# A change to a kernel

A Trainium2 kernel in raw Bass. Each change is traced through the code before it is run; then its result is given, and at the end why.

## The inputs

From the reference program:

~~~python
kernel_name = 'mk_vit_tower_cls_d2_tok_img1024_r4_02f7ba'
~~~

The reference program's inputs, by name, type and shape:

~~~text
x: float32 [64, 64, 64, 3]
cls_tok: float32 [1, 1, 256]
L0_tok_W: float32 [768, 256]
L0_attn_W_qkv: float32 [768, 256]
L0_attn_b_qkv: float32 [768]
L0_attn_W_out: float32 [256, 256]
L0_attn_b_out: float32 [256]
L0_ffn_in_proj_w: float32 [768, 256]
L0_ffn_in_proj_b: float32 [768]
L0_ffn_out_proj_w: float32 [256, 256]
L0_ffn_out_proj_b: float32 [256]
L0_ffn_gate_w: float32 [8, 256]
L0_ffn_gate_b: float32 [8]
L0_ffn_expert_w: float32 [8, 256, 256]
L0_ffn_expert_b: float32 [8, 256]
L0_ffn_ln1_w: float32 [256]
L0_ffn_ln1_b: float32 [256]
L0_ffn_ln2_w: float32 [256]
L0_ffn_ln2_b: float32 [256]
L1_attn_w_gate: float32 [256, 4]
L1_attn_w_q: float32 [256, 128]
L1_attn_w_k: float32 [4, 256, 128]
L1_attn_w_v: float32 [4, 256, 256]
L1_attn_w_gk1: float32 [4, 256, 16]
L1_attn_w_gk2: float32 [4, 16, 128]
L1_attn_b_gk: float32 [4, 128]
L1_attn_w_ks: float32 [256, 128]
L1_attn_w_vs: float32 [256, 256]
L1_attn_w_gk1s: float32 [256, 16]
L1_attn_w_gk2s: float32 [16, 128]
L1_attn_b_gks: float32 [128]
L1_attn_w_g: float32 [256, 256]
L1_attn_w_o: float32 [256, 256]
L1_attn_norm_w: float32 [64]
L1_ffn_Wr: float32 [256, 8]
L1_ffn_Wg: float32 [8, 256, 512]
L1_ffn_Wu: float32 [8, 256, 512]
L1_ffn_Wd: float32 [8, 512, 256]
L1_ffn_Sg: float32 [256, 512]
L1_ffn_Su: float32 [256, 512]
L1_ffn_Sd: float32 [512, 256]
~~~

## The kernel

This version passes the check below. Parts that the changes do not touch are left out, as marked.

~~~python
from contextlib import ExitStack
import concourse.bass as bass
from concourse import mybir
F32 = mybir.dt.float32
BF16 = mybir.dt.bfloat16
U32 = mybir.dt.uint32
ALU = mybir.AluOpType
ACT = mybir.ActivationFunctionType
AX = mybir.AxisListType
B, PATCHES, S = 64, 16, 17
E = 256
KC = E // 128
FEAT = 768
FC = FEAT // 128
SEQS = 7
TOK = SEQS * S
GROUPS = -(-B // SEQS)
PAIRS = GROUPS // 2
H0, D0 = 16, 16
NE0 = 8
H1, DK, DV = 4, 32, 64
MEM, CAP, LOW = 4, 9, 16
SLOT = 64
PAIRM = MEM // 2
NE1, FF = 8, 512
EPS = 1e-5
FAR = -1e30
GATE_NORM = 16.0
QSCALE1 = float(DK) ** -0.5
DM = MEM * CAP * SLOT
DALL = DM + S * TOK
TILES = (2 * B * S + NE1 * 127) // 128
FULL = -(-B * S // 128)
EW = 2 * KC * FF + (FF // 128) * E
PACKS = {
# ... lines 36 to 49 left out
PACKS["route"] = [("turner", 128), ("tri", TOK), ("ones", TOK), ("eight", NE1), ("valid", GROUPS), ("step_g", NE1 * GROUPS), ("step_e", NE1),
                  ("fills", FULL), ("tile_no", TILES)]
WIDTH = {k: sum(w for _, w in v) for k, v in PACKS.items()}
def view(ap, off, *dims):
    return bass.AP(ap.tensor, ap.offset + off, [list(ap.ap[0])] + [list(d) for d in dims])
class Steps:
    def __init__(self, eng, sem):
        self.eng, self.sem = eng, sem
        self.n, self.last = 0, {0: 0, 1: 0}
    def mark(self, ins, u):
        ins.then_inc(self.sem, 1)
        self.n += 1
        self.last[u] = self.n
    def wait(self, u):
        self.eng.wait_ge(self.sem, self.last[u])
    def end(self):
        self.eng.wait_ge(self.sem, self.n)
        self.eng.sem_clear(self.sem)
def tower_kernel(nc, xp_d, packs_d, masks_d, experts_d, x_d, xs_d, y_d, out_d):
    with ExitStack() as ctx, ExitStack() as phase1:
        def keep(name, shape, dt=F32):
            return ctx.enter_context(nc.sbuf_tensor(name, shape, dt))
        def sb(name, shape, dt=F32):
            return phase1.enter_context(nc.sbuf_tensor(name, shape, dt))
        def sem(name):
            return ctx.enter_context(nc.semaphore(name))
        PS = [ctx.enter_context(nc.psum_tensor(f"ps{u}", [128, 4, 512], F32)) for u in (0, 1)]
# ... lines 77 to 80 left out
        C = {}
# ... lines 82 to 91 left out
        def two(name, shape, dt=F32):
            return [sb(f"{name}{u}", shape, dt) for u in (0, 1)]
        xp = two("patches", [128, FC * TOK])
        h = two("h", [128, E])
        xn = two("xn", [128, E])
        xa = two("xa", [128, E])
        hb = two("hb", [128, E])
# ... lines 99 to 121 left out
        U = two("area", [128, DALL])
        SC = H0 * TOK
# ... lines 124 to 131 left out
        NZ = MEM * SLOT + TOK
# ... lines 133 to 135 left out
        OH = [U[u][:, 1024:1280] for u in (0, 1)]
# ... lines 137 to 147 left out
        hmT = [U[u][:, 2560:2560 + 4 * TOK] for u in (0, 1)]
        x_landed = [sem(f"x_landed{u}") for u in (0, 1)]
        tok_used = [sem(f"tok_used{u}") for u in (0, 1)]
        done = [sem(f"done{u}") for u in (0, 1)]
        landed = {k: sem(f"landed_{k}") for k in [*PACKS, "masks"]}
        out_stored = sem("out_stored")
        x_stored = [sem(f"x_stored{u}") for u in (0, 1)]
        cleared = sem("rows_cleared")
        dve_step, act_step, pool_step, pool_ready = sem("dve_step"), sem("act_step"), sem("pool_step"), sem("pool_ready")
        (stats, rstd_ready, norm, turned, turn_copied, qkv, qk_copied, km_ready, v_copied, scores, shifted,
         exped, p_turned, pt_act, pt_dve, av, attended, res_ready, projected, gate, logits, softmaxed,
         roped, experts, exp_read, c_ready, c_turned, c_copied, bias_ready, affine, g_prod, sh_prod, vs_prod,
         sh_copied, g_exped, routed, counted, onehot, weighted, gathered, xg_copied, oh_turned, oh_copied,
         z1_prod, z1_copied, qm_prod, qm_copied, vm_prod, z2_prod, zabs, lned, exponents, dexped, mem_prod,
         sh_pairs, a_prod, a_spread, om_prod, om_copied, o_prod, gated, gw_ready, up_prod, ff_exped, inner_ready,
         inner_turned, inner_copied, rms_ms, rms_ready, xf_norm) = (sem(n) for n in (
            "stats", "rstd_ready", "norm", "turned", "turn_copied", "qkv", "qk_copied", "km_ready", "v_copied",
            "scores", "shifted", "exped", "p_turned", "pt_act", "pt_dve", "av", "attended", "res_ready",
            "projected", "gate", "logits", "softmaxed", "roped", "experts", "exp_read", "c_ready", "c_turned",
            "c_copied", "bias_ready", "affine", "g_prod", "sh_prod", "vs_prod", "sh_copied", "g_exped", "routed",
            "counted", "onehot", "weighted", "gathered", "xg_copied", "oh_turned", "oh_copied", "z1_prod",
            "z1_copied", "qm_prod", "qm_copied", "vm_prod", "z2_prod", "zabs", "lned", "exponents", "dexped",
            "mem_prod", "sh_pairs", "a_prod", "a_spread", "om_prod", "om_copied", "o_prod", "gated", "gw_ready",
            "up_prod", "ff_exped", "inner_ready", "inner_turned", "inner_copied", "rms_ms", "rms_ready", "xf_norm"))
        def nth(i, k, per_group, u):
            return i * (2 * per_group) + 2 * k + u + 1
        LN, TURN = 6, 8
        UU = (0, 1)
        block_ctx = ExitStack()
        block = block_ctx.enter_context(nc.Block())
        @block.sync
        def _(sp):
            sp.dma_start(pack["tok"][:], packs_d["tok"]).then_inc(landed["tok"], 16)
            for u in UU:
                sp.dma_start(xp[u][:], xp_d[u]).then_inc(x_landed[u], 16)
            sp.dma_start(masks[:], masks_d).then_inc(landed["masks"], 16)
            for k in ("l0", "l0f", "l1", "route"):
                sp.dma_start(pack[k][:], packs_d[k]).then_inc(landed[k], 16)
            with sp.Fori(1, PAIRS) as i:
                for u in UU:
                    sp.wait_ge(tok_used[u], i)
                    sp.dma_start(xp[u][:], xp_d[bass.ds(2 * i + u, 1)].rearrange("o p f -> (o p) f")).then_inc(x_landed[u], 16)
            sp.wait_ge(pool_ready, 1)
            for j in range(TILES):
                sp.dma_start(xs_d[j * 128:(j + 1) * 128, :], zeros[:]).then_inc(cleared, 16)
        @block.tensor
        def _(pe):
            mm, tp = nc.tensor.matmul, nc.tensor.transpose
            pe.wait_ge(landed["tok"], 16)
            with pe.Fori(0, PAIRS) as i:
                def turn(k, src, n):
                    for u in UU:
                        for c in range(n):
                            s = src(u, c)
                            last = tp(PS[u][:, 3, c * TOK:(c + 1) * TOK], s, C["ident"][:TOK, :TOK])
                        last.then_inc(turned, 1)
                for u in UU:
                    pe.wait_ge(x_landed[u], (i + 1) * 16)
                    pe.wait_ge(done[u], i)
                    mm(PS[u][:TOK, 0, 0:E], C["is_cls"][0:1, :], C["cls"][0:1, :], start=True, stop=False)
                    for c in range(FC):
                        last = mm(PS[u][:TOK, 0, 0:E], xp[u][:, c * TOK:(c + 1) * TOK], C["w_tok"][:, c * E:(c + 1) * E],
                                  start=False, stop=(c == FC - 1))
                    last.then_inc(tok_used[u], 1)
                for k in (0, 1):
                    if k == 0:
                        for u in UU:
                            pe.wait_ge(norm, nth(i, 0, LN, u))
                            tp(PS[u][:, 3, 0:TOK], xn[u][:TOK, 0:128], C["ident"][:TOK, :TOK])
                            tp(PS[u][:, 3, TOK:2 * TOK], xn[u][:TOK, 128:256], C["ident"][:TOK, :TOK]).then_inc(turned, 1)
                        pe.wait_ge(landed["l0"], 16)
                        pe.wait_ge(landed["masks"], 16)
                    else:
                        for u in UU:
                            pe.wait_ge(norm, nth(i, 1, LN, u))
                            pe.wait_ge(roped, nth(i, 0, 1, u))
                            for c in range(4):
                                s = (xa[u] if c < 2 else rr[u])[:TOK, (c % 2) * 128:(c % 2 + 1) * 128]
                                last = tp(PS[u][:, 3, c * TOK:(c + 1) * TOK], s, C["ident"][:TOK, :TOK])
# ... lines 227 to 255 left out
                    for u in UU:
                        pe.wait_ge(pt_act, nth(i, k, 2, u))
                        pe.wait_ge(pt_dve, nth(i, k, 2, u))
                        W = D0 + 1
# ... lines 260 to 302 left out
                for u in UU:
                    pe.wait_ge(norm, nth(i, 4, LN, u))
                    for c in range(KC):
                        last = tp(PS[u][:, 3, c * TOK:(c + 1) * TOK], xn[u][:TOK, c * 128:(c + 1) * 128], C["ident"][:TOK, :TOK])
                    last.then_inc(turned, 1)
                for u in UU:
# ... lines 309 to 327 left out
                for u in UU:
                    pe.wait_ge(onehot, nth(i, 0, 1, u))
                    for c in range(KC):
                        last = mm(PS[u][:, 1, c * 256:(c + 1) * 256], xn[u][:TOK, c * 128:(c + 1) * 128], OH[u][:TOK, :], start=True, stop=True)
                    last.then_inc(gathered, 1)
                for u in UU:
# ... lines 334 to 401 left out
                for u in UU:
                    pe.wait_ge(norm, nth(i, 5, LN, u))
                    for c in range(KC):
                        last = tp(PS[u][:, 3, c * TOK:(c + 1) * TOK], xn[u][:TOK, c * 128:(c + 1) * 128], C["ident"][:TOK, :TOK])
                    last.then_inc(turned, 1)
                for u in UU:
# ... lines 408 to 427 left out
        def _(act):
            A = nc.scalar.activation
            nc.scalar.preload_act_table_set("natural_log_exp_and_others")
            act.wait_ge(landed["l0"], 16)
            act.wait_ge(landed["l1"], 16)
            with act.Fori(0, PAIRS) as i:
                own = Steps(act, act_step)
                def copy_turn(k, n):
                    for u in UU:
                        act.wait_ge(turned, nth(i, k, TURN, u))
                        A(xT[u][:, 0:n * TOK], PS[u][:, 3, 0:n * TOK], ACT.Copy).then_inc(turn_copied, 1)
                def softmax_exp(k, n, dst):
                    for u in UU:
                        act.wait_ge(logits, nth(i, k, 3, u))
                        A(dst[u][:TOK, 0:n], d8[u][:TOK, 0:n], ACT.Exp, accum_out=ssum[u][:TOK, :]).then_inc(softmaxed, 1)
# ... lines 443 to 492 left out
                for u in UU:
                    act.wait_ge(exponents, nth(i, 0, 1, u))
                    A(U[u][:], Dp[:], ACT.Exp, scale=1.0 / GATE_NORM).then_inc(dexped, 1)
                for u in UU:
                    act.wait_ge(om_prod, nth(i, 0, 1, u))
                    A(oM[u][:], PS[u][:, 1, :], ACT.Copy).then_inc(om_copied, 1)
                copy_turn(6, 2)
                copy_turn(7, 2)
                softmax_exp(2, NE1, pr)
                for u in UU:
                    act.wait_ge(up_prod, nth(i, 0, 1, u))
                    A(eg[u][:TOK, :], PS[u][:TOK, 1, :], ACT.Exp, scale=-1.0).then_inc(ff_exped, 1)
                for u in UU:
                    act.wait_ge(inner_turned, nth(i, 0, 1, u))
                    A(hmT[u][:], PS[u][:, 3, 0:4 * TOK], ACT.Copy).then_inc(inner_copied, 1)
                own.end()
        @block.gpsimd
        def _(pool):
            G = nc.gpsimd
            for u in UU:
                G.memset(vS[u][:], 1.0)
                G.memset(pr4[u][:], -1.0)
                G.memset(AbM[u][:], 0.0)
            G.memset(half[:, 0:4], -0.5)
            G.memset(half[:, 4:5], EPS)
            G.memset(zeros[:], 0.0)
            G.memset(Dp[:], FAR).then_inc(pool_ready, 1)
            pool.wait_ge(pool_ready, 1)
            for k in ("l0", "l0f", "l1"):
                pool.wait_ge(landed[k], 16)
            with pool.Fori(0, PAIRS) as i:
                own = Steps(pool, pool_step)
                def inverse_root(k):
                    for u in UU:
                        pool.wait_ge(stats, nth(i, k, LN, u))
                        own.mark(G.tensor_tensor(ve[u][:TOK, :], mv[u][:TOK, 1:2], half[:TOK, 4:5], ALU.add), u)
                    for u in UU:
                        own.wait(u)
                        G.tensor_tensor(rstd[u][:TOK, :], ve[u][:TOK, :], half[:TOK, 0:1], ALU.pow).then_inc(rstd_ready, 1)
                def keys_by_head(k):
                    for u in UU:
                        pool.wait_ge(qk_copied, nth(i, k, 2, u))
                        for c in range(2):
                            last = G.tensor_tensor(view(kPT[u], c * 8 * TOK, [TOK, 8], [1, TOK]), view(kT[u], c * TOK, [0, 8], [1, TOK]),
                                                   view(C["headmask"], 0, [1, 8], [0, TOK]), ALU.mult)
                        last.then_inc(km_ready, 1)
                def affine_norm(k, w, b):
                    for u in UU:
                        pool.wait_ge(norm, nth(i, 2 + k, LN, u))
                        own.mark(G.tensor_tensor(xn[u][:TOK, :], xn[u][:TOK, :], C[w][:TOK, :], ALU.mult), u)
                    for u in UU:
                        own.wait(u)
                        if k == 0:
                            G.tensor_tensor(xa[u][:TOK, :], xn[u][:TOK, :], C[b][:TOK, :], ALU.add).then_inc(affine, 1)
                        else:
                            own.mark(G.tensor_tensor(xn[u][:TOK, :], xn[u][:TOK, :], C[b][:TOK, :], ALU.add), u)
                inverse_root(0)
                for u in UU:
                    pool.wait_ge(norm, nth(i, 0, LN, u))
                    G.tensor_tensor(hb[u][:TOK, :], h[u][:TOK, :], C["bo0"][:TOK, :], ALU.add).then_inc(res_ready, 1)
                keys_by_head(0)
                inverse_root(1)
                for u in UU:
                    pool.wait_ge(norm, nth(i, 1, LN, u))
                    G.tensor_tensor(rq[u][:TOK, :], xa[u][:TOK, :], C["rope_cos"][:TOK, :], ALU.mult)
                    G.tensor_tensor(view(rr[u][:TOK], 0, [2, 128]), view(xa[u][:TOK], 1, [2, 128]), C["rope_sin"][:TOK, :], ALU.mult)
                    own.mark(G.tensor_tensor(view(rr[u][:TOK], 1, [2, 128]), view(xa[u][:TOK], 0, [2, 128]), C["rope_sin"][:TOK, :], ALU.mult), u)
                for u in UU:
                    own.wait(u)
                    own.mark(G.tensor_tensor(view(rr[u][:TOK], 0, [2, 128]), view(rq[u][:TOK], 0, [2, 128]), view(rr[u][:TOK], 0, [2, 128]), ALU.subtract), u)
                    G.tensor_tensor(view(rr[u][:TOK], 1, [2, 128]), view(rq[u][:TOK], 1, [2, 128]), view(rr[u][:TOK], 1, [2, 128]), ALU.add).then_inc(roped, 1)
                    G.tensor_tensor(hb[u][:TOK, :], xa[u][:TOK, :], C["bo1"][:TOK, :], ALU.add).then_inc(res_ready, 1)
                keys_by_head(1)
                inverse_root(2)
                affine_norm(0, "ln1_w", "ln1_b")
                inverse_root(3)
                affine_norm(1, "ln2_w", "ln2_b")
                for u in UU:
                    own.wait(u)
                    G.tensor_tensor(h[u][:TOK, :], h[u][:TOK, :], xn[u][:TOK, :], ALU.add).then_inc(affine, 1)
                inverse_root(4)
                for u in UU:
                    pool.wait_ge(onehot, nth(i, 0, 1, u))
                    G.tensor_tensor(view(OHw[u][:TOK], 0, [SLOT, MEM], [1, SLOT]), view(OH[u][:TOK], 0, [SLOT, MEM], [1, SLOT]),
                                    view(w2[u][:TOK], 0, [1, MEM], [0, SLOT]), ALU.mult).then_inc(weighted, 1)
                    own.mark(G.tensor_tensor(gs[u][:TOK, :], gs[u][:TOK, :], C["norm_w"][:TOK, :], ALU.mult), u)
                for u in UU:
                    pool.wait_ge(dexped, nth(i, 0, 1, u))
                    e = view(U[u][:], DM, [TOK, S], [1, TOK])
                    own.mark(G.tensor_tensor(e, e, view(kS[u][:], 0, [0, S], [1, TOK]), ALU.mult), u)
                    own.wait(u)
                    e = view(U[u][:], DM, [TOK, S], [S, SEQS], [1, S])
                    G.tensor_tensor(e, e, view(qS[u][:], 0, [1, S], [S, SEQS], [0, S]), ALU.mult).then_inc(sh_pairs, 1)
                for u in UU:
                    pool.wait_ge(rms_ms, nth(i, 0, 1, u))
                    G.tensor_tensor(rs4[u][:TOK, :], mse[u][:TOK, :], half[:TOK, 0:4], ALU.pow).then_inc(rms_ready, 1)
                inverse_root(5)
                for u in UU:
                    pool.wait_ge(norm, nth(i, 5, LN, u))
                    G.dma_start(x_d[bass.ds((2 * i + u) * TOK, TOK), :], xn[u][:TOK, :]).then_inc(x_stored[u], 16)
                own.end()
        @block.vector
        def _(dve):
            V = nc.vector
            TT, TS, STT = V.tensor_tensor, V.tensor_scalar, V.scalar_tensor_tensor
            dve.wait_ge(pool_ready, 1)
            for k in ("l0", "l0f", "l1"):
                dve.wait_ge(landed[k], 16)
            with dve.Fori(0, PAIRS) as i:
                own = Steps(dve, dve_step)
                mark, wait = own.mark, own.wait
                def layer_norm(k, src, dst):
                    for u in UU:
                        wait(u)
                        mark(V.bn_stats(st[u][:TOK, :], src[u][:TOK, :]), u)
                    for u in UU:
                        wait(u)
                        V.bn_aggr(mv[u][:TOK, :], st[u][:TOK, :]).then_inc(stats, 1)
                    for u in UU:
                        dve.wait_ge(rstd_ready, nth(i, k, LN, u))
                        TS(dst[u][:TOK, :], src[u][:TOK, :], mv[u][:TOK, 0:1], rstd[u][:TOK, :], ALU.subtract, ALU.mult).then_inc(norm, 1)
                def top_two(k, n, p):
                    for u in UU:
# ... lines 616 to 620 left out
                    for u in UU:
                        dve.wait_ge(softmaxed, nth(i, k, 3, u))
                        mark(V.reciprocal(rsum[u][:TOK, :], ssum[u][:TOK, :]), u)
                    for u in UU:
                        wait(u)
                        mark(TS(p[u][:TOK, 0:n], p[u][:TOK, 0:n], rsum[u][:TOK, :], None, ALU.mult), u)
                    for u in UU:
                        wait(u)
                        mark(V.max(mx8[u][:TOK, :], p[u][:TOK, :]), u)
                    for u in UU:
                        wait(u)
                        mark(V.max_index(ix[u][:TOK, :], mx8[u][:TOK, :], p[u][:TOK, :]), u)
                    for u in UU:
                        wait(u)
                        mark(V.tensor_copy(ixf[u][:TOK, :], ix[u][:TOK, 0:2]), u)
                    for u in UU:
                        wait(u)
                        STT(c0[u][:TOK, 0:n], C["iota8"][:TOK, 0:n], ixf[u][:TOK, 0:1], p[u][:TOK, 0:n], ALU.is_equal, ALU.mult)
                        mark(STT(c1[u][:TOK, 0:n], C["iota8"][:TOK, 0:n], ixf[u][:TOK, 1:2], p[u][:TOK, 0:n], ALU.is_equal, ALU.mult), u)
                for u in UU:
                    dve.wait_ge(x_stored[u], i * 16)
                    dve.wait_ge(tok_used[u], i + 1)
                    mark(V.tensor_copy(h[u][:TOK, :], PS[u][:TOK, 0, 0:E]), u)
                layer_norm(0, h, xn)
                for k in (0, 1):
                    for u in UU:
                        dve.wait_ge(qkv, nth(i, k, 2, u))
                        TT(view(vS[u][:TOK], 0, [D0 + 1, H0], [1, D0]), view(PS[u][:TOK, 2, :], 0, [D0, H0], [1, D0]),
                           view(C[f"bv{k}"][:TOK], 0, [D0, H0], [1, D0]), ALU.add).then_inc(v_copied, 1)
                    for u in UU:
                        dve.wait_ge(scores, nth(i, k, 2, u))
                        s = view(PS[u][:TOK, 0, :], 0, [512, 4], [TOK, 4], [1, TOK])
                        mark(V.tensor_reduce(mxh[u][:TOK, :], s, AX.X, ALU.max), u)
                        wait(u)
                        TT(view(dA[u][:TOK], 0, [4 * TOK, 4], [TOK, 4], [1, TOK]), s, view(mxh[u][:TOK], 0, [4, 4], [1, 4], [0, TOK]),
                           ALU.subtract).then_inc(shifted, 1)
                    for u in UU:
                        dve.wait_ge(p_turned, i * 8 + 4 * k + 2 * u + 2)
                        V.tensor_copy(view(kPT[u][:TOK], 8 * TOK, [4 * TOK, 2], [1, 4 * TOK]),
                                      view(PS[u][:TOK, 2, :], 0, [512, 2], [1, 4 * TOK])).then_inc(pt_dve, 1)
                    for u in UU:
# ... lines 662 to 667 left out
                    for u in UU:
                        dve.wait_ge(projected, nth(i, k, 4, u))
                        dve.wait_ge(res_ready, nth(i, k, 2, u))
                        dst = (h, xn)[k]
                        mark(TT(dst[u][:TOK, :], PS[u][:TOK, 1, 0:E], hb[u][:TOK, :], ALU.add), u)
                    if k == 0:
                        layer_norm(1, h, xa)
                    else:
                        layer_norm(2, xn, xn)
                for u in UU:
                    dve.wait_ge(gate, nth(i, 0, 3, u))
# ... lines 679 to 698 left out
                for u in UU:
                    dve.wait_ge(bias_ready, nth(i, 0, 1, u))
                    mark(TT(acc[u][:TOK, :], acc[u][:TOK, :], PS[u][:TOK, 0, 256:512], ALU.add), u)
                layer_norm(3, acc, xn)
                for u in UU:
                    dve.wait_ge(affine, nth(i, 1, 2, u))
                layer_norm(4, h, xn)
                for u in UU:
                    dve.wait_ge(gate, nth(i, 1, 3, u))
# ... lines 708 to 749 left out
                       view(code[u][:TOK], 0, [1, MEM], [0, SLOT]), ALU.is_equal).then_inc(onehot, 1)
                for u in UU:
                    dve.wait_ge(vm_prod, nth(i, 0, 1, u))
                    V.tensor_copy(vM[u][:], PS[u][:, 2, :])
                for u in UU:
                    dve.wait_ge(z2_prod, nth(i, 0, 1, u))
                    TT(view(zz[u], 0, [SLOT, MEM], [1, SLOT]), view(PS[u][:, 3, :], 0, [SLOT, MEM], [1, SLOT]),
                       view(C["bgk"], 0, [1, MEM], [0, SLOT]), ALU.add)
                    mark(TS(zz[u][:, 256:NZ], PS[u][:, 3, 256:NZ], C["bgk"][:, MEM:MEM + 1], None, ALU.add), u)
                for u in UU:
                    wait(u)
                    STT(az[u], zz[u], -1.0, zz[u], ALU.mult, ALU.max).then_inc(zabs, 1)
                for u in UU:
                    dve.wait_ge(lned, nth(i, 0, 1, u))
                    mark(STT(lgz[u], zz[u], 0.0, az[u], ALU.min, ALU.subtract), u)
                for u in UU:
                    wait(u)
                    mark(V.tensor_tensor_scan(Gc[u][:], C["keep"], lgz[u], 0.0, ALU.mult, ALU.add), u)
                for u in UU:
                    wait(u)
                    dve.wait_ge(dexped, 2 * i + u)
                    for t in range(CAP):
                        TT(view(Dp[:], t * MEM * SLOT, [SLOT, MEM], [CAP, SEQS], [1, t + 1]),
                           view(Gc[u][:], t, [SLOT, MEM], [CAP, SEQS], [0, t + 1]),
                           view(Gc[u][:], 0, [SLOT, MEM], [CAP, SEQS], [1, t + 1]), ALU.subtract)
                    for t in range(S):
                        last = TT(view(Dp[:], DM + t * TOK, [S, SEQS], [1, t + 1]),
                                  view(Gc[u][:], 256 + t, [S, SEQS], [0, t + 1]),
                                  view(Gc[u][:], 256, [S, SEQS], [1, t + 1]), ALU.subtract)
                    last.then_inc(exponents, 1)
                for u in UU:
                    dve.wait_ge(dexped, nth(i, 0, 1, u))
                    dve.wait_ge(qm_copied, nth(i, 0, 1, u))
                    e = view(U[u][:], 0, [MEM * SLOT, CAP], [1, MEM * SLOT])
                    mark(TT(e, e, view(kM[u][:], 0, [0, CAP], [1, MEM * SLOT]), ALU.mult), u)
                    wait(u)
                    e = view(U[u][:], 0, [SLOT, MEM * CAP], [CAP, SEQS], [1, CAP])
                    TT(e, e, view(qP[u][:], 0, [SEQS, MEM * CAP], [1, SEQS], [0, CAP]), ALU.mult).then_inc(mem_prod, 1)
                for u in UU:
                    dve.wait_ge(a_prod, nth(i, 0, 1, u))
                    for m in range(MEM):
                        p, mp = (m % 2) * SLOT, m // 2
                        TT(view(AbM[u][p:p + SLOT], mp * H1 * 128 + (m % 2) * SLOT, [128, H1], [CAP, SEQS], [1, CAP]),
                           view(PS[u][p:p + SLOT, 0, :], mp * 36, [1, H1], [0, SEQS], [4, CAP]),
                           view(C["bmask9"][p:p + SLOT], 0, [0, H1], [1, SEQS], [0, CAP]), ALU.mult)
                    TT(view(AbS[u][:TOK], 0, [TOK, H1], [S, SEQS], [1, S]), view(PS[u][:TOK, 0, :], 72, [1, H1], [0, SEQS], [4, S]),
                       view(C["bmask17"][:TOK], 0, [0, H1], [1, SEQS], [0, S]), ALU.mult).then_inc(a_spread, 1)
                for u in UU:
                    dve.wait_ge(o_prod, nth(i, 0, 1, u))
                    mark(V.tensor_copy(oS[u][:TOK, :], PS[u][:TOK, 2, 0:E]), u)
                for u in UU:
                    wait(u)
# ... lines 802 to 815 left out
                for u in UU:
                    dve.wait_ge(projected, nth(i, 2, 4, u))
                    mark(TT(h[u][:TOK, :], h[u][:TOK, :], PS[u][:TOK, 1, 0:E], ALU.add), u)
                layer_norm(5, h, xn)
                for u in UU:
                    dve.wait_ge(gate, nth(i, 2, 3, u))
# ... lines 822 to 838 left out
                for u in UU:
                    dve.wait_ge(projected, nth(i, 3, 4, u))
                    TT(view(h_all[:TOK], (2 * i + u) * E, [1, E]), h[u][:TOK, :], PS[u][:TOK, 1, 0:E], ALU.add).then_inc(done[u], 1)
                own.end()
        block_ctx.close()
        phase1.close()
        expert_phase(nc, ctx, PS, C, pack, h_all, picked, x_stored, cleared, out_stored, experts_d, x_d, xs_d, y_d, out_d)
def expert_phase(nc, ctx, PS, C, pack, h_all, picked, x_stored, cleared, out_stored, experts_d, x_d, xs_d, y_d, out_d):
    def sb(name, shape, dt=F32):
        return ctx.enter_context(nc.sbuf_tensor(name, shape, dt))
    def sem(name):
        return ctx.enter_context(nc.semaphore(name))
    GE = GROUPS * NE1
# ... lines 852 to 855 left out
    psum_, wgt = sb("p_sum", [128, GROUPS]), [sb(f"wgt{k}", [128, GROUPS]) for k in (0, 1)]
    over, nt, tend, t128 = sb("over", [128, NE1 * FULL]), sb("nt", [128, NE1]), sb("tend", [128, NE1]), sb("t128", [128, NE1])
    posf, posu = sb("posf", [128, 2 * GROUPS]), sb("posu", [128, 2 * GROUPS], U32)
    past, tef, teu = sb("past", [128, TILES * NE1]), sb("tef", [128, TILES]), sb("teu", [128, TILES], mybir.dt.int32)
    xs, xsT, eg, hm, hmT, y = ([sb(f"{n}{u}", [128, w]) for u in (0, 1)]
                               for n, w in (("xs", E), ("xsT", E), ("ex", FF), ("hm2", FF), ("hmT2", FF), ("y", E)))
    x_back, rout, counts, placed, scattered, tile_exp = (sem(n) for n in (
        "x_back", "rout", "counts", "placed", "scattered", "tile_exp"))
    w_landed = sem("w_landed")
    row_landed, y_stored = [sem(f"row_landed{u}") for u in (0, 1)], [sem(f"y_stored{u}") for u in (0, 1)]
    r_turned, r_copied, upped, e_exped, inner, i_turned, i_copied, downed, y_copied, dstep = (sem(n) for n in (
        "r_turned", "r_copied", "upped", "e_exped", "inner", "i_turned", "i_copied", "downed", "y_copied", "dstep"))
    fetched = [sem(f"fetched{g}") for g in range(GROUPS)]
    summed = sem("summed")
    UU = (0, 1)
    def rows_of(g):
        return min(TOK, B * S - g * TOK)
    block = ctx.enter_context(nc.Block())
    @block.sync
    def _(sp):
        for u in UU:
            sp.wait_ge(x_stored[u], PAIRS * 16)
        for g in range(GROUPS):
            sp.dma_start(rows[:rows_of(g), g * E:(g + 1) * E], x_d[g * TOK:g * TOK + rows_of(g), :]).then_inc(x_back, 16)
        for e in range(NE1):
            sp.dma_start(wx[:, e * EW:(e + 1) * EW], experts_d[:, e * EW:(e + 1) * EW]).then_inc(w_landed, 16)
        sp.wait_ge(scattered, 2 * GROUPS * 16)
        for u in UU:
            sp.dma_start(xs[u][:], xs_d[u * 128:(u + 1) * 128, :]).then_inc(row_landed[u], 16)
        with sp.Fori(1, TILES // 2) as i:
            for u in UU:
                sp.wait_ge(r_turned, 2 * i + u - 1)
                sp.dma_start(xs[u][:], xs_d[bass.ds((2 * i + u) * 128, 128), :]).then_inc(row_landed[u], 16)
        for g in range(GROUPS):
            sp.wait_ge(summed, g + 1)
            sp.dma_start(out_d[g * TOK:g * TOK + rows_of(g), :], h_all[:rows_of(g), g, :]).then_inc(out_stored, 16)
        sp.wait_ge(out_stored, GROUPS * 16)
    @block.tensor
    def _(pe):
        mm, tp = nc.tensor.matmul, nc.tensor.transpose
        pe.wait_ge(rout, 1)
        mm(PS[0][:TOK, 0, 0:GE], C["tri"][:TOK, :], both[:TOK, :], start=True, stop=True)
        mm(PS[0][:TOK, 0, GE:2 * GE], C["ones"][:TOK, :], both[:TOK, :], start=True, stop=True).then_inc(counts, 1)
        def turn_rows(u, landed, read):
            pe.wait_ge(row_landed[u], landed)
            if read is not None:
                pe.wait_ge(y_copied, read)
            tp(PS[u][:, 0, 0:128], xs[u][:, 0:128], C["turner"])
            tp(PS[u][:, 0, 128:256], xs[u][:, 128:256], C["turner"]).then_inc(r_turned, 1)
        def up(u, n, e_at):
            pe.wait_ge(r_copied, n)
            for p in range(2):
                for c in range(KC):
                    last = mm(PS[u][:, 1 + p, :], xsT[u][:, c * 128:(c + 1) * 128],
                              view(wx[:], e_at + (p * KC + c) * FF, [1, FF]), start=(c == 0), stop=(c == KC - 1))
            last.then_inc(upped, 1)
        def turn_inner(u, n):
            pe.wait_ge(inner, n)
            for c in range(4):
                last = tp(PS[u][:, 3, c * 128:(c + 1) * 128], hm[u][:, c * 128:(c + 1) * 128], C["turner"])
            last.then_inc(i_turned, 1)
        def down(u, n, e_at):
            pe.wait_ge(i_copied, n)
            for c in range(4):
                last = mm(PS[u][:, 0, 256:512], hmT[u][:, c * 128:(c + 1) * 128],
                          view(wx[:], e_at + 2 * KC * FF + c * E, [1, E]), start=(c == 0), stop=(c == 3))
            last.then_inc(downed, 1)
        def expert_of(j):
            return pe.value_load(teu[0:1, bass.ds(j, 1)], min_val=0, max_val=(NE1 - 1) * EW)
        pe.wait_ge(tile_exp, 1)
        turn_rows(0, 16, None)
        turn_rows(1, 16, None)
        pe.wait_ge(w_landed, NE1 * 16)
        up(0, 1, expert_of(0))
        with pe.Fori(0, TILES // 2 - 1) as i:
            e0, e1, e2 = expert_of(2 * i), expert_of(2 * i + 1), expert_of(2 * i + 2)
            up(1, 2 * i + 2, e1)
            turn_inner(0, 2 * i + 1)
            down(0, 2 * i + 1, e0)
            turn_rows(0, i * 16 + 32, 2 * i + 1)
            up(0, 2 * i + 3, e2)
            turn_inner(1, 2 * i + 2)
            down(1, 2 * i + 2, e1)
            turn_rows(1, i * 16 + 32, 2 * i + 2)
        e0, e1 = expert_of(TILES - 2), expert_of(TILES - 1)
        up(1, TILES, e1)
        turn_inner(0, TILES - 1)
        down(0, TILES - 1, e0)
        turn_inner(1, TILES)
        down(1, TILES, e1)
    @block.scalar
    def _(act):
        A = nc.scalar.activation
        def copy_rows(u, n):
            act.wait_ge(r_turned, n)
            A(xsT[u][:], PS[u][:, 0, 0:256], ACT.Copy).then_inc(r_copied, 1)
        def exp_up(u, n):
            act.wait_ge(upped, n)
            A(eg[u][:], PS[u][:, 1, :], ACT.Exp, scale=-1.0).then_inc(e_exped, 1)
        def copy_inner(u, n):
            act.wait_ge(i_turned, n)
            A(hmT[u][:], PS[u][:, 3, :], ACT.Copy).then_inc(i_copied, 1)
        def copy_y(u, n, stored):
            act.wait_ge(downed, n)
            act.wait_ge(y_stored[u], stored)
            A(y[u][:], PS[u][:, 0, 256:512], ACT.Copy).then_inc(y_copied, 1)
        copy_rows(0, 1)
        copy_rows(1, 2)
        exp_up(0, 1)
        with act.Fori(0, TILES // 2 - 1) as i:
            exp_up(1, 2 * i + 2)
            copy_inner(0, 2 * i + 1)
            copy_y(0, 2 * i + 1, i * 16)
            copy_rows(0, 2 * i + 3)
            exp_up(0, 2 * i + 3)
            copy_inner(1, 2 * i + 2)
            copy_y(1, 2 * i + 2, i * 16)
            copy_rows(1, 2 * i + 4)
        exp_up(1, TILES)
        copy_inner(0, TILES - 1)
        copy_y(0, TILES - 1, (TILES // 2 - 1) * 16)
        copy_inner(1, TILES)
        copy_y(1, TILES, (TILES // 2 - 1) * 16)
    @block.gpsimd
    def _(pool):
        G = nc.gpsimd
        pool.wait_ge(placed, 1)
        pool.wait_ge(x_back, GROUPS * 16)
        pool.wait_ge(cleared, TILES * 16)
        for k in (0, 1):
            for g in range(GROUPS):
                n = rows_of(g)
                G.indirect_dma_start(xs_d, bass.IndirectOffsetOnAxis(posu[:n, k * GROUPS + g:k * GROUPS + g + 1], 0),
                                     rows[:n, g * E:(g + 1) * E], None).then_inc(scattered, 16)
        with pool.Fori(0, TILES // 2) as i:
            for u in UU:
                pool.wait_ge(y_copied, 2 * i + u + 1)
                G.dma_start(y_d[bass.ds((2 * i + u) * 128, 128), :], y[u][:]).then_inc(y_stored[u], 16)
        for u in UU:
            pool.wait_ge(y_stored[u], (TILES // 2) * 16)
        for g in range(GROUPS):
            n = rows_of(g)
            for k in (0, 1):
                at = (2 * g + k) * E
                G.indirect_dma_start(rows[:n, at:at + E], None, y_d,
                                     bass.IndirectOffsetOnAxis(posu[:n, k * GROUPS + g:k * GROUPS + g + 1], 0)).then_inc(fetched[g], 16)
    @block.vector
    def _(dve):
        V = nc.vector
        TT, TS, STT = V.tensor_tensor, V.tensor_scalar, V.scalar_tensor_tensor
        n_steps = [0]
        def link(ins):
            ins.then_inc(dstep, 1)
            n_steps[0] += 1
            dve.wait_ge(dstep, n_steps[0])
        T = slice(0, TOK)
        g_of, e_of = [1, GROUPS], [GROUPS, NE1]
        link(TT(psum_[T, :], view(picked[T], 2, [4, GROUPS]), view(picked[T], 3, [4, GROUPS]), ALU.add))
        link(TS(psum_[T, :], psum_[T, :], 1e-20, None, ALU.add))
        link(V.reciprocal(psum_[T, :], psum_[T, :]))
        for k in (0, 1):
            link(TT(wgt[k][T, :], view(picked[T], 2 + k, [4, GROUPS]), psum_[T, :], ALU.mult))
            link(TT(view(oh[k][T], 0, e_of, g_of), view(C["eight"][T], 0, [1, NE1], [0, GROUPS]),
                    view(picked[T], k, [0, NE1], [4, GROUPS]), ALU.is_equal))
            link(TT(view(oh[k][T], 0, e_of, g_of), view(oh[k][T], 0, e_of, g_of), view(C["valid"][T], 0, [0, NE1], g_of), ALU.mult))
        TT(both[T, :], oh[0][T, :], oh[1][T, :], ALU.add).then_inc(rout, 1)
        dve.wait_ge(counts, 1)
        link(V.tensor_copy(tot[T, :], PS[0][T, 0, GE:2 * GE]))
        link(V.tensor_tensor_scan(incl[T, :], C["step_g"][T, :], tot[T, :], 0.0, ALU.mult, ALU.add))
        link(TT(view(over[T], 0, [FULL, NE1], [1, FULL]), view(incl[T], GROUPS - 1, [GROUPS, NE1], [0, FULL]),
                view(C["fills"][T], 0, [0, NE1], [1, FULL]), ALU.is_gt))
        link(V.tensor_reduce(nt[T, :], view(over[T], 0, [FULL, NE1], [1, FULL]), AX.X, ALU.add))
        link(V.tensor_tensor_scan(tend[T, :], C["step_e"][T, :], nt[T, :], 0.0, ALU.mult, ALU.add))
        link(TT(t128[T, :], tend[T, :], nt[T, :], ALU.subtract))
        link(TS(t128[T, :], t128[T, :], 128.0, -1.0, ALU.mult, ALU.add))
        link(TT(pos[T, :], incl[T, :], tot[T, :], ALU.subtract))
        link(TT(pos[T, :], pos[T, :], PS[0][T, 0, 0:GE], ALU.add))
        link(TT(view(pos[T], 0, e_of, g_of), view(pos[T], 0, e_of, g_of), view(t128[T], 0, [1, NE1], [0, GROUPS]), ALU.add))
        for k in (0, 1):
            link(TT(cum[T, :], pos[T, :], oh[k][T, :], ALU.mult))
            link(V.tensor_reduce(posf[T, k * GROUPS:(k + 1) * GROUPS], view(cum[T], 0, g_of, e_of), AX.X, ALU.add))
        V.tensor_copy(posu[T, :], posf[T, :]).then_inc(placed, 1)
        link(TT(view(past[T], 0, [NE1, TILES], [1, NE1]), view(C["tile_no"][T], 0, [1, TILES], [0, NE1]),
                view(tend[T], 0, [0, TILES], [1, NE1]), ALU.is_ge))
        link(V.tensor_reduce(tef[T, :], view(past[T], 0, [NE1, TILES], [1, NE1]), AX.X, ALU.add))
        link(TS(tef[T, :], tef[T, :], float(NE1 - 1), float(EW), ALU.min, ALU.mult))
        V.tensor_copy(teu[T, :], tef[T, :]).then_inc(tile_exp, 1)
        own = n_steps[0]
        per = 6
        def swish(u, base, n):
            dve.wait_ge(e_exped, n)
            TS(eg[u][:], eg[u][:], 1.0, None, ALU.add).then_inc(dstep, 1)
            dve.wait_ge(dstep, base + 1)
            V.reciprocal(eg[u][:], eg[u][:]).then_inc(dstep, 1)
            dve.wait_ge(dstep, base + 2)
            TT(eg[u][:], eg[u][:], PS[u][:, 1, :], ALU.mult).then_inc(dstep, 1)
            dve.wait_ge(dstep, base + 3)
            TT(hm[u][:], eg[u][:], PS[u][:, 2, :], ALU.mult).then_inc(inner, 1)
        with dve.Fori(0, TILES // 2) as i:
            for u in UU:
                swish(u, i * per + own + 3 * u, 2 * i + u + 1)
        n_steps[0] += 3 * TILES
        for g in range(GROUPS):
            n = rows_of(g)
            dve.wait_ge(fetched[g], 32)
            link(STT(h_all[:n, g, :], rows[:n, 2 * g * E:(2 * g + 1) * E], wgt[0][:n, g:g + 1], h_all[:n, g, :], ALU.mult, ALU.add))
            STT(h_all[:n, g, :], rows[:n, (2 * g + 1) * E:(2 * g + 2) * E], wgt[1][:n, g:g + 1], h_all[:n, g, :], ALU.mult, ALU.add).then_inc(summed, 1)
def _pack_arrays(inp, np):
    f = np.float32
    def rows(w):
        k, n = w.shape
        return w.reshape(k // 128, 128, n).transpose(1, 0, 2).reshape(128, -1)
    def row(v, n=128):
        return np.broadcast_to(v.reshape(1, -1), (n, v.size))
    def col(v):
        return v.reshape(-1, 128).T
# ... lines 1072 to 1092 left out
    a["rope_cos"] = np.tile(np.repeat(np.cos(ang), 2, axis=1), (1, H0))
    a["rope_sin"] = np.tile(np.sin(ang), (1, H0))
# ... lines 1095 to 1108 left out
    a["w_o"], a["norm_w"] = rows(inp["L1_attn_w_o"]), row(np.tile(inp["L1_attn_norm_w"], H1))
# ... lines 1110 to 1115 left out
    a["keep"] = row(np.concatenate([np.tile((slot % CAP != 0) & (slot < SEQS * CAP), MEM), pos != 0]).astype(f))
# ... lines 1117 to 1125 left out
    a["step_g"] = row(np.tile(np.arange(GROUPS) != 0, NE1).astype(f))
    a["step_e"] = row(np.ones(NE1, f))
    a["fills"] = row(np.arange(FULL, dtype=f) * 128)
    a["tile_no"] = row(np.arange(TILES, dtype=f))
    out = {}
    for k, parts in PACKS.items():
# ... lines 1132 to 1139 left out
def kernel(**inputs):
    import ml_dtypes
    import numpy as np
    import concourse.bacc as bacc
    from concourse.bass_utils import run_bass_kernel_spmd as run
    inp = {k: np.asarray(v) for k, v in inputs.items()}
    packs = _pack_arrays(inp, np)
# ... lines 1147 to 1163 left out
    aps = {k: nc.dram_tensor(k, a.shape, mybir.dt.from_np(a.dtype), kind="ExternalInput").ap() for k, a in arrays.items()}
    out = nc.dram_tensor("out_0_dram", (B * S, E), F32, kind="ExternalOutput").ap()
    x_d = nc.dram_tensor("expert_in", (GROUPS * TOK, E), F32, kind="Internal").ap()
    xs_d = nc.dram_tensor("expert_rows", (TILES * 128, E), F32, kind="Internal").ap()
    y_d = nc.dram_tensor("expert_out", (TILES * 128, E), F32, kind="Internal").ap()
    tower_kernel(nc, aps["in_patches"], {k: aps[f"in_{k}"] for k in PACKS}, aps["in_masks"], aps["in_experts"], x_d, xs_d, y_d, out)
    r = run(nc, [arrays], core_ids=[0])
    return r.results[0]["out_0_dram"].reshape(B, S, E)
~~~

## The check

Each version is built for the chip and then run in the instruction-level simulator with its race detector on. The run must end, and the outputs must be finite and agree with the reference within bounds. A version can fail by a data race, a semaphore race, a deadlock, NaN or inf, wrong values, a read of memory that it has not written, or a refusal by the build. The simulator fills memory that was never written with NaN and refuses most reads of bytes that still belong to an earlier tile.

## Change 1, to the kernel above

~~~diff
--- before.py
+++ after.py
@@ -183,13 +183,19 @@
             sp.dma_start(masks[:], masks_d).then_inc(landed["masks"], 16)
             for k in ("l0", "l0f", "l1", "route"):
                 sp.dma_start(pack[k][:], packs_d[k]).then_inc(landed[k], 16)
-            with sp.Fori(1, PAIRS) as i:
-                for u in UU:
-                    sp.wait_ge(tok_used[u], i)
-                    sp.dma_start(xp[u][:], xp_d[bass.ds(2 * i + u, 1)].rearrange("o p f -> (o p) f")).then_inc(x_landed[u], 16)
             sp.wait_ge(pool_ready, 1)
             for j in range(TILES):
                 sp.dma_start(xs_d[j * 128:(j + 1) * 128, :], zeros[:]).then_inc(cleared, 16)
+            def store_inputs(i):
+                for u in UU:
+                    sp.wait_ge(norm, nth(i, 5, LN, u))
+                    sp.dma_start(x_d[bass.ds((2 * i + u) * TOK, TOK), :], xn[u][:TOK, :]).then_inc(x_stored[u], 16)
+            with sp.Fori(0, PAIRS - 1) as i:
+                for u in UU:
+                    sp.wait_ge(tok_used[u], i + 1)
+                    sp.dma_start(xp[u][:], xp_d[bass.ds(2 * i + 2 + u, 1)].rearrange("o p f -> (o p) f")).then_inc(x_landed[u], 16)
+                store_inputs(i)
+            store_inputs(PAIRS - 1)
         @block.tensor
         def _(pe):
             mm, tp = nc.tensor.matmul, nc.tensor.transpose
@@ -203,7 +209,7 @@
                         last.then_inc(turned, 1)
                 for u in UU:
                     pe.wait_ge(x_landed[u], (i + 1) * 16)
-                    pe.wait_ge(done[u], i)
+                    pe.wait_ge(done[u], i + 1)
                     mm(PS[u][:TOK, 0, 0:E], C["is_cls"][0:1, :], C["cls"][0:1, :], start=True, stop=False)
                     for c in range(FC):
                         last = mm(PS[u][:TOK, 0, 0:E], xp[u][:, c * TOK:(c + 1) * TOK], C["w_tok"][:, c * E:(c + 1) * E],
@@ -517,6 +523,10 @@
             G.memset(half[:, 4:5], EPS)
             G.memset(zeros[:], 0.0)
             G.memset(Dp[:], FAR).then_inc(pool_ready, 1)
+            for u in UU:
+                pool.sem_inc(done[u], 1)
+                pool.sem_inc(x_stored[u], 16)
+            pool.sem_inc(dexped, 1)
             pool.wait_ge(pool_ready, 1)
             for k in ("l0", "l0f", "l1"):
                 pool.wait_ge(landed[k], 16)
@@ -577,7 +587,7 @@
                                     view(w2[u][:TOK], 0, [1, MEM], [0, SLOT]), ALU.mult).then_inc(weighted, 1)
                     own.mark(G.tensor_tensor(gs[u][:TOK, :], gs[u][:TOK, :], C["norm_w"][:TOK, :], ALU.mult), u)
                 for u in UU:
-                    pool.wait_ge(dexped, nth(i, 0, 1, u))
+                    pool.wait_ge(dexped, nth(i, 0, 1, u) + 1)
                     e = view(U[u][:], DM, [TOK, S], [1, TOK])
                     own.mark(G.tensor_tensor(e, e, view(kS[u][:], 0, [0, S], [1, TOK]), ALU.mult), u)
                     own.wait(u)
@@ -587,9 +597,6 @@
                     pool.wait_ge(rms_ms, nth(i, 0, 1, u))
                     G.tensor_tensor(rs4[u][:TOK, :], mse[u][:TOK, :], half[:TOK, 0:4], ALU.pow).then_inc(rms_ready, 1)
                 inverse_root(5)
-                for u in UU:
-                    pool.wait_ge(norm, nth(i, 5, LN, u))
-                    G.dma_start(x_d[bass.ds((2 * i + u) * TOK, TOK), :], xn[u][:TOK, :]).then_inc(x_stored[u], 16)
                 own.end()
         @block.vector
         def _(dve):
@@ -638,7 +645,7 @@
                         STT(c0[u][:TOK, 0:n], C["iota8"][:TOK, 0:n], ixf[u][:TOK, 0:1], p[u][:TOK, 0:n], ALU.is_equal, ALU.mult)
                         mark(STT(c1[u][:TOK, 0:n], C["iota8"][:TOK, 0:n], ixf[u][:TOK, 1:2], p[u][:TOK, 0:n], ALU.is_equal, ALU.mult), u)
                 for u in UU:
-                    dve.wait_ge(x_stored[u], i * 16)
+                    dve.wait_ge(x_stored[u], (i + 1) * 16)
                     dve.wait_ge(tok_used[u], i + 1)
                     mark(V.tensor_copy(h[u][:TOK, :], PS[u][:TOK, 0, 0:E]), u)
                 layer_norm(0, h, xn)
@@ -767,7 +774,7 @@
                     mark(V.tensor_tensor_scan(Gc[u][:], C["keep"], lgz[u], 0.0, ALU.mult, ALU.add), u)
                 for u in UU:
                     wait(u)
-                    dve.wait_ge(dexped, 2 * i + u)
+                    dve.wait_ge(dexped, 2 * i + u + 1)
                     for t in range(CAP):
                         TT(view(Dp[:], t * MEM * SLOT, [SLOT, MEM], [CAP, SEQS], [1, t + 1]),
                            view(Gc[u][:], t, [SLOT, MEM], [CAP, SEQS], [0, t + 1]),
@@ -778,7 +785,7 @@
                                   view(Gc[u][:], 256, [S, SEQS], [1, t + 1]), ALU.subtract)
                     last.then_inc(exponents, 1)
                 for u in UU:
-                    dve.wait_ge(dexped, nth(i, 0, 1, u))
+                    dve.wait_ge(dexped, nth(i, 0, 1, u) + 1)
                     dve.wait_ge(qm_copied, nth(i, 0, 1, u))
                     e = view(U[u][:], 0, [MEM * SLOT, CAP], [1, MEM * SLOT])
                     mark(TT(e, e, view(kM[u][:], 0, [0, CAP], [1, MEM * SLOT]), ALU.mult), u)
@@ -874,7 +881,7 @@
     @block.sync
     def _(sp):
         for u in UU:
-            sp.wait_ge(x_stored[u], PAIRS * 16)
+            sp.wait_ge(x_stored[u], (PAIRS + 1) * 16)
         for g in range(GROUPS):
             sp.dma_start(rows[:rows_of(g), g * E:(g + 1) * E], x_d[g * TOK:g * TOK + rows_of(g), :]).then_inc(x_back, 16)
         for e in range(NE1):
@@ -882,10 +889,16 @@
         sp.wait_ge(scattered, 2 * GROUPS * 16)
         for u in UU:
             sp.dma_start(xs[u][:], xs_d[u * 128:(u + 1) * 128, :]).then_inc(row_landed[u], 16)
-        with sp.Fori(1, TILES // 2) as i:
+        def store_results(i):
             for u in UU:
-                sp.wait_ge(r_turned, 2 * i + u - 1)
-                sp.dma_start(xs[u][:], xs_d[bass.ds((2 * i + u) * 128, 128), :]).then_inc(row_landed[u], 16)
+                sp.wait_ge(y_copied, 2 * i + u + 1)
+                sp.dma_start(y_d[bass.ds((2 * i + u) * 128, 128), :], y[u][:]).then_inc(y_stored[u], 16)
+        with sp.Fori(0, TILES // 2 - 1) as i:
+            for u in UU:
+                sp.wait_ge(r_turned, 2 * i + u + 1)
+                sp.dma_start(xs[u][:], xs_d[bass.ds((2 * i + 2 + u) * 128, 128), :]).then_inc(row_landed[u], 16)
+            store_results(i)
+        store_results(TILES // 2 - 1)
         for g in range(GROUPS):
             sp.wait_ge(summed, g + 1)
             sp.dma_start(out_d[g * TOK:g * TOK + rows_of(g), :], h_all[:rows_of(g), g, :]).then_inc(out_stored, 16)
@@ -965,20 +978,22 @@
         with act.Fori(0, TILES // 2 - 1) as i:
             exp_up(1, 2 * i + 2)
             copy_inner(0, 2 * i + 1)
-            copy_y(0, 2 * i + 1, i * 16)
+            copy_y(0, 2 * i + 1, i * 16 + 16)
             copy_rows(0, 2 * i + 3)
             exp_up(0, 2 * i + 3)
             copy_inner(1, 2 * i + 2)
-            copy_y(1, 2 * i + 2, i * 16)
+            copy_y(1, 2 * i + 2, i * 16 + 16)
             copy_rows(1, 2 * i + 4)
         exp_up(1, TILES)
         copy_inner(0, TILES - 1)
-        copy_y(0, TILES - 1, (TILES // 2 - 1) * 16)
+        copy_y(0, TILES - 1, (TILES // 2) * 16)
         copy_inner(1, TILES)
-        copy_y(1, TILES, (TILES // 2 - 1) * 16)
+        copy_y(1, TILES, (TILES // 2) * 16)
     @block.gpsimd
     def _(pool):
         G = nc.gpsimd
+        for u in UU:
+            pool.sem_inc(y_stored[u], 16)
         pool.wait_ge(placed, 1)
         pool.wait_ge(x_back, GROUPS * 16)
         pool.wait_ge(cleared, TILES * 16)
@@ -987,12 +1002,8 @@
                 n = rows_of(g)
                 G.indirect_dma_start(xs_d, bass.IndirectOffsetOnAxis(posu[:n, k * GROUPS + g:k * GROUPS + g + 1], 0),
                                      rows[:n, g * E:(g + 1) * E], None).then_inc(scattered, 16)
-        with pool.Fori(0, TILES // 2) as i:
-            for u in UU:
-                pool.wait_ge(y_copied, 2 * i + u + 1)
-                G.dma_start(y_d[bass.ds((2 * i + u) * 128, 128), :], y[u][:]).then_inc(y_stored[u], 16)
         for u in UU:
-            pool.wait_ge(y_stored[u], (TILES // 2) * 16)
+            pool.wait_ge(y_stored[u], (TILES // 2 + 1) * 16)
         for g in range(GROUPS):
             n = rows_of(g)
             for k in (0, 1):
~~~

### Trace

1. Hunks in order.
- SP, phase 1: the `xs_d` clears move ahead of the loop. The `xp` prefetch loop is re-indexed from 0. The `x_d` stores of `xn[u]` move here from Pool, touching `tok_used`, `x_landed`, `norm`, `x_stored`.
- PE: the `done[u]` wait becomes i+1.
- Pool, phase 1: new `sem_inc` of `done[u]` by 1, `x_stored[u]` by 16 and `dexped` by 1. The `dexped` wait rises by 1, and the `x_d` DMA and its `norm` wait go.
- DVE: the `x_stored` wait becomes (i+1)*16, and two `dexped` waits rise by 1.
- SP, expert phase: the `x_stored` wait becomes (PAIRS+1)*16. The `xs` loop is re-indexed, with the `y_d` stores inside it.
- ACT: the `y_stored` waits rise by 16.
- Pool, expert phase: `sem_inc(y_stored[u], 16)`, store loop removed, final wait raised by 16.

2. Constants: GROUPS = 10, PAIRS = 5, TOK = 119. TILES = (2176+1016)//128 = 24, so TILES//2 = 12.

3. Prefetch indices. The old trip i=1 waited `tok_used` ≥ 1 and loaded slab 2+u. The new trip i=0 waits `i + 1` = 1 and loads `2 * i + 2 + u` = 2+u. Middle trip i=2: wait 3, slabs 6 and 7. Last trip i=3: wait 4, slabs 8 and 9, which is the end of ten slabs. `x_landed` reaches 5*16, and PE's last wait is (4+1)*16. The mapping is unchanged.

4. Can SP's in-order stream stall phase 1? The early `sp.wait_ge(pool_ready, 1)` is met by the `Dp` memset, which Pool issues before any wait. Pair 0's loads are already issued. In trip 0 SP issues the loads of pair 1, then waits `norm` ≥ 11 and 12. DVE reaches those from pair 0 alone. DVE at pair 1 waits `x_stored` ≥ 32, which is the store just issued. SP trip 1 waits `tok_used` ≥ 2, which needs `x_landed` ≥ 32 (issued) and `done` ≥ 2 (DVE pair 0 finishes without needing more from SP). The last store waits `norm` ≥ 59 and 60, and DVE makes 12 per pair, 60 in all. No cycle appears.

5. `x_stored` counts. Pool adds 16. DVE trip 0 waits 16, trip 2 waits 48 = 16 + two stores, trip 4 waits 80 = 16 + four. The expert SP waits 96 = 16 + 5*16. Could a partial DMA count help meet a wait? Store i is issued only after `norm` of LN 5 in trip i, which DVE reaches after its own `x_stored` wait for store i-1. So one DMA per semaphore is in flight. With 119 partitions an HWDGE copy uses 7 engines and the sequencer writes the other 9 at once. Only the full 16 means landed, and every wait uses a full multiple of 16.

6. Can the Pool increment of `x_stored` be confused with a store's? The chain is Pool inc, DVE wait ≥16, LN 0 and onward, `norm` 11, SP wait, DMA. The first DMA increment is therefore after the Pool increment. The Trainium skill's DMA rules ask for one dedicated semaphore that is 0 at first DMA use. Here it is 16, and it has two kinds of incrementer. The printed code does not show a check that enforces this. The absolute counts are right, since both incrementers here, Pool's `sem_inc` and the SP store, add to whatever value is there. This remains a residual risk, not a traced failure.

7. `done[u]`: PE trip 0 waits 1. DVE's first `then_inc(done[u], 1)` depends on PE's trip 0, hence on Pool's inc. Trip 1 waits 2 = Pool + DVE pair 0, and trip 4 waits 5. Unique.

8. `dexped`: DVE trip 0, u=0 waits 1, which is Pool's. Could ACT's first inc supply it? ACT waits `exponents` ≥ 1, which DVE issues after this very wait, so no. For u=1 it waits 2 = Pool + ACT's first. The multiply waits are 2 and 3. Middle trip i=2, u=0: the wait of 5 = Pool + four exps, so the previous readers of shared `Dp` are finished. Pool's waits `nth(i,0,1,u) + 1` are 2 and 3 at trip 0, matching U[0] and U[1]. Waits on `dexped` or `done` in the left-out lines cannot be checked.

9. Does a `sem_inc` in the sequencer precede the memsets' completion, and does data rest on it? It can precede it. But DVE and SP wait `pool_ready`, attached to the last memset, and PE's `done` wait carries no Pool data on trip 0. The signal is used only as a starting credit.

10. The removed Pool wait on `norm` LN 5: what did it order? It kept Pool's next `rstd` and `ve` writes behind DVE's read of `rstd`. Now Pool waits `stats` nth(i+1,0). DVE issues that only after `x_stored` ≥ (i+2)*16, raised by the SP store, which waited `norm` LN 5. The two-step path orders the read ahead of the write for each u. `mv` is written by DVE after the same wait. `own.end()` still waits all Pool marks before its clear, and the removed DMA carried no mark.

11. `xn[u]`: the SP DMA reads after `norm` LN 5. The next writer is DVE's LN 0 of the next trip, after `x_stored` for both u. Pool's affine writes come later still. The last SP read is covered by the expert wait of 96, and `x_d` is read after it. F32 to F32, SBUF to DRAM, is legal on SP.

12. Expert SP, trip 0: `r_turned` ≥ 1 loads tile 2, ≥ 2 loads tile 3, then it waits `y_copied` 1 and 2. Does producing `y_copied` 2 need a load that SP has not issued? PE trip 0 needs `turn_rows(0, 32, 1)`, tile 2, issued. `turn_rows(1, 32, 2)` needs tile 3, issued. Trip 5: `r_turned` ≥ 11 and 12, made by the prelude and PE trips 0 to 4 (2+10 = 12), then tiles 12 and 13. The last trip, 10, loads 22 and 23. `store_results(11)` waits 23 and 24. No deadlock.

13. `y_stored`: `copy_y` in trip 0 waits 16, the Pool credit. Trip 5 waits 96 = 16 + 5*16, the stores of trips 0 to 4. The final one waits 192 = 16 + 11*16. The Pool end waits 208 = 16 + 12*16. Could a store increment arrive before Pool's? The store needs `y_copied`, after ACT's wait ≥16, so no. Pool issues this increment before `placed`, so nothing blocks it. Each store follows ACT's wait for the preceding one.

14. Removed Pool waits on `y_copied`: later Pool fetches overwrite `rows`, which the scatters read. SP waited `scattered` ≥ 320 before loading `xs`, and that leads through `y_copied` and the SP stores to Pool's 208. `y_d` is complete at that value for both u. Ordered.

15. Moved clears: `cleared` reaches 24*16 as before, and Pool still waits on it before scattering. The `zeros` source is set before `pool_ready`.

16. Weighing. Every count closes and no cycle or unordered pair was found. The riskiest access is the SP store of `xn` together with Pool's reuse of `rstd`, closed by `dve.wait_ge(x_stored[u], (i + 1) * 16)`. The remaining doubt is the credit of 16 placed by an engine on semaphores that DMAs then increment, and the unseen waits. The forecast is that it passes.

Verdict before the run: it passes the check (chance of passing: 75 in 100).

### Result

The version failed with a data race.

~~~text
RaceCondition: Single-core race (core 0)
WRITE(oh0) without proper synchronization with prior op READ(xn0) that updates x_stored0 to 96, but this WRITE only waited on x_stored0 >= 80. The prior op is SDMA packets on HWDGE queue of SP (qSPDynamicHW) engines 0,1,2,3,4,5,6 (#48 on engine 0).
Prior Instruction I-137 :  SP DMACopy wait:S[norm]>=59 out=[dt.float32@expert_in_set+243712:[[256, 119], [1, 256]]] in=[dt.float32@xn0_set:[[256, 119], [1, 256]]] queue=qSPDynamicHW mode=Copy oob_is_err=True cce_op=AluOpType.bypass single_packet=False ant_dge_precooked=True  update:S[x_stored0]+=16
Current Instruction I-2565 : DVE TensorTensor wait:S[dstep]>=4 out=[dt.float32@oh0_set:[[80, 119], [1, 80]]] in=[dt.float32@pack_route_set+366:[[505, 119], [1, 8], [0, 10]], dt.float32@picked_set:[[40, 119], [0, 8], [4, 10]]] op=AluOpType.is_equal  update:S[dstep]++1
~~~

## Trying a fix

The message says that the DVE write of `oh0`, I-2565, can overtake the read of `xn0` by the SP store I-137, which waits `norm` >= 59 and brings `x_stored0` to 96. `phase1.close()` releases `xn0` and the expert tensors reuse its bytes. In trip 4 the last DVE wait is (4+1)*16 = 80, which covers the credit and four stores. Only the expert SP waits (PAIRS+1)*16 = 96, and the first DVE writes there depend on nothing SP does. Step 11 looked at `x_d` and missed this reuse. The line that set it off is the final `store_inputs(PAIRS - 1)`, moved from Pool to SP. DVE needs both full counts before its first expert write. The other engines' SBUF writes there already follow the expert SP wait.

~~~diff
--- before.py
+++ after.py
@@ -1022,4 +1022,6 @@
         T = slice(0, TOK)
         g_of, e_of = [1, GROUPS], [GROUPS, NE1]
+        for u in UU:
+            dve.wait_ge(x_stored[u], (PAIRS + 1) * 16)
         link(TT(psum_[T, :], view(picked[T], 2, [4, GROUPS]), view(picked[T], 3, [4, GROUPS]), ALU.add))
         link(TS(psum_[T, :], psum_[T, :], 1e-20, None, ALU.add))
~~~

DVE now starts its expert writes only when `x_stored[u]` holds 96 for both u, the credit of 16 plus five stores, so the reads of `xn0` and `xn1` have ended. SP issues the last stores without waiting on expert DVE work, so no cycle arises. The `y_stored` stores are already closed by the Pool wait of 208. The remaining risk is a second overlap or a wait in a left-out line that this first race hid. Chance of passing: 86 in 100.

The patched version passed the check.

The pass confirms that DVE's wait for the full count on both `x_stored` semaphores orders its expert writes behind the last stores; the patched version was not run on a chip. This cures the fault and keeps the stores on SP. It gives up only the overlap of DVE's first routing work with those stores. The same wait at the end of SP's phase-1 block is another place, provided that closing the block joins the engines.

## Why change 1 failed

By the Trainium skill's DMA page, only the full completion count shows that a DMA is finished. Before the change DVE also waited for just 64 of 80, but Pool issued the store; likely the block's close covers Pool's own DMAs and not SP's queue. A late read would put `oh0` bytes into `x_d`. The rest of trip 4 must still run first, so actual harm on a chip is unclear.

The trace in hindsight. Step 11 went wrong. It says "The last SP read is covered by the expert wait of 96". That wait protects SP's reload of `x_d` and does not hold DVE. The step asked who next writes `xn` inside the loop and never asked who next owns its bytes after `phase1.close()`. The printed `sb` of each phase puts that question, and step 5's counts answer it for DVE.

Step 10 examined the removed Pool block for its `norm` wait but not for the DMA's move to another queue at the end of the block.

Step 16 named the SP store of `xn` as the riskiest access but called it closed by a DVE wait that never covers the last store. It ranked the `sem_inc` credits as the remaining doubt; the message does not object to them, and the patched version passes with them in place. That pass does not settle the rule for a chip that step 6 names, a semaphore at 0 at its first DMA use. The counts in steps 2, 12 and 13 hold when recounted.

To carry over. When a DMA that reads or writes a phase-scoped buffer moves to another engine's queue, check that its full final count is waited for before the bytes are reused. A wait by one engine in the next phase does not by itself hold another engine that reuses them.
